# A change to a kernel

A Trainium2 kernel in raw Bass. Each change is traced through the code before it is run; then its result is given, and at the end why.

## The inputs

From the reference program:

~~~python
kernel_name = 'mk_flamingo_gated_d2_seqx_r4_598e35'
~~~

The reference program's inputs, by name, type and shape:

~~~text
x: float32 [8, 112, 256]
ctx_1024: float32 [8, 375, 256]
g_xattn: float32 [2]
g_ffn: float32 [2]
L0_ffn_w1: float32 [1024, 256]
L0_ffn_conv_w: float32 [1024, 1, 3]
L0_ffn_conv_b: float32 [1024]
L0_ffn_w2: float32 [256, 1024]
L1_xattn_Wq: float32 [256, 256]
L1_xattn_bq: float32 [256]
L1_xattn_Wk: float32 [256, 256]
L1_xattn_bk: float32 [256]
L1_xattn_Wv: float32 [256, 256]
L1_xattn_bv: float32 [256]
L1_xattn_Wo: float32 [256, 256]
L1_xattn_bo: float32 [256]
L1_ffn_input_patterns: float32 [2048, 256]
L1_ffn_process_input_weights: float32 [1024, 2048]
L1_ffn_process_values: float32 [1024, 128]
L1_ffn_output_input_weights: float32 [2048, 128]
L1_ffn_output_patterns: float32 [2048, 256]
~~~

## The kernel

This version passes the check below. Parts that the changes do not touch are left out, as marked.

~~~python
import numpy as np
import concourse.bass as bass
from concourse import mybir
from contextlib import ExitStack
F32, BF16, I32 = mybir.dt.float32, mybir.dt.bfloat16, mybir.dt.int32
ALU = mybir.AluOpType
ACT = mybir.ActivationFunctionType
AX = mybir.AxisListType
B, S, D, SC = 8, 112, 256, 375
DH = D // 128
KB, RB = 8, 47
SH = S // 2
# ... lines 13 to 16 left out
HID, HT = 1024, 8
NH, HD = 16, 16
# ... lines 19 to 25 left out
UP0 = 3
# ... lines 27 to 31 left out
HB = B // 2
# ... lines 33 to 35 left out
NI, NP, NO, DPV = 2048, 1024, 2048, 128
NIT, NPT, NOT = NI // 128, NP // 128, NO // 128
BIG = 1.0e30
MAGIC = 12582912.0
TOK = B * S
# ... lines 41 to 43 left out
        self.name, self.banks, self.nth, self.nth_drain, self.before = name, banks, nth, nth_drain, before
# ... lines 45 to 50 left out
    def add(self, name, *banks):
        before = []
        for b in banks:
            if self.last[b] is not None and self.last[b] not in before:
                before.append(self.last[b])
        self.uses[banks[0]] += 1
        if (name if isinstance(name, str) else name[0]) not in SIGNALLED_BY_RESULT:
            self.drains[banks[0]] += 1
        g = Group(name, banks, self.uses[banks[0]], self.drains[banks[0]], before)
        for b in banks:
            self.last[b] = g
        self.groups[name] = g
    def __getitem__(self, name):
        return self.groups[name]
def plan_psum():
    p = PsumPlan(8)
    n = [0]
    def ring(name, banks=tuple(range(8))):
        p.add(name, banks[n[0] % len(banks)])
        n[0] += 1
    for b in range(2):
        for h in range(DH):
            ring(("ctxT", b, h))
    for half in range(2):
        for h in range(DH):
            ring(("lnT0", h, half))
    for b in range(B):
        ring(("aaT", b))
        if b + 2 < B:
            for h in range(DH):
                ring(("ctxT", b + 2, h))
        ring(("dist", b))
    for half in range(2):
        for k in range(KB):
            ring(("skew", half, k))
    for m in range(DW):
        ring(("dwave", m))
    for w in range(4):
        ring(("attnWT", w))
    ring("wsum")
    ring("bo")
    for b in range(B):
        for c in range(KCH):
            ring(("V", b, c))
# ... lines 95 to 99 left out
        for h in range(2):
            p.add(("ternT", w, h), 2 * w + h)
    for j in range(7, -1, -1):
        p.add(("path", j), (6, 7)[j % 2])
    n[0] = 0
    for b in range(B):
        ring(("expand", b))
    for half in range(2):
# ... lines 108 to 119 stand in the diff
    for pair in range(HB):
        p.add(("ffn_down", pair), pair)
    for half in range(2):
        for h in range(DH):
            p.add(("lnT2", h, half), 4 + 2 * half + h)
        for t in range(2):
# ... lines 126 to 153 left out
    for m in range(NOT // 4):
        p.add(("oiwT", m), 4 + m)
    n[0] = 0
    for p_ in range(NPT):
        for m in range(NIT // 4):
            ring(("piwT", p_, m), (0, 1, 2, 3))
    for k in range(3):
# ... lines 161 to 164 left out
        p.add(("selT", k), 7)
        if k == 0:
            p.add(("process", 0), 0)
            p.add(("process", 1), 1)
            p.add(("processT", 0), 2)
            p.add(("processT", 1), 3)
            p.add("pmaxT", 0)
# ... lines 172 to 177 stand in the diff
        p.add(("spread", b), b % 4)
    return p
def build_program(nc, x_in, ctx_in, g_xattn, g_ffn, w1_in, conv_w, conv_b, w2_in,
                  wq_in, bq_in, wk_in, bk_in, wv_in, bv_in, wo_in, bo_in,
                  pat_in, piw_in, pval_in, oiw_in, opat_in, out, key_parts, keys):
    plan = plan_psum()
    ctx = ExitStack()
    with ctx:
        class Region:
            def __init__(self, start):
                self.at = start
            def take(self, name, shape, dt=F32):
                size = int(np.prod(shape[1:])) * (2 if dt == BF16 else 4)
                h = nc.alloc_sbuf_tensor_at(name, list(shape), dt, offset=self.at)
                self.at += (size + 31) // 32 * 32
                return h
        top = (nc.sbuf_base + 63) // 64 * 64
        ra = Region(top)
        ident = ra.take("ident", [128, 128])
        identb = ra.take("identb", [128, 128], BF16)
        ones = ra.take("ones", [128, 128])
        same = [ra.take(f"same{n}", [B * n, B * n], BF16) for n in (NIT, NPT)]
        under = [ra.take(f"under{n}", [B * n, B * n], BF16) for n in (NIT, NPT)]
# ... lines 201 to 236 left out
        cb = ra.take("cb", [128, HT])
        cws = ra.take("cws", [128, HT, 3])
# ... lines 239 to 277 left out
        rz.at = max(rz.at, c0 + 4 * 2 * B * ROWS)
# ... lines 279 to 290 left out
        rd = Region(max(rx.at, rn0.at, r_at + 4 * B * CT * S))
        turn = [rd.take(f"turn{d}", [128, 128]) for d in range(2)]
        meet = [rd.take(f"meet{d}", [128, KB, 128]) for d in range(2)]
        scratch = Region(rw.at + 4 * CT * B * D)
# ... lines 295 to 309 left out
        assert scratch.at <= last_stack + 2 * NH * SC
        rf = Region(c0)
        hs = rf.take("hs", [128, HT, TOK])
        q2_at = rf.at
        ln1 = rf.take("ln1", [S, B, D])
        qx = rf.take("qx", [S, B, D], BF16)
        qxT = rf.take("qxT", [128, DH, TOK], BF16)
        sxbc_at = rf.at
# ... lines 318 to 323 stand in the diff
        assert q2_at + 2 * HT * TOK <= sxbc_at
        rt = Region(c0)
        exps = Region(rt.at)
        ln2 = rt.take("ln2", [S, B, D])
        ln2T = rt.take("ln2T", [128, DH, TOK])
        E = exps.take("E", [KC, 6, 4 * S])
        rt.at = max(rt.at, exps.at)
        queries_at = rt.at
        qx32 = rt.take("qx32", [128, 2, TOK])
        after_queries = rt.at
# ... lines 334 to 341 left out
        loads = Region(max(rd.at, rf.at) - 4 * (NIT * D + NOT * DPV + NOT * D + NPT * DPV))
        assert rt.at <= loads.at
        patT = Region(last_stack).take("patT", [128, DH, NI])
        ln3 = Region(exps.at).take("ln3", [S, HB, D])
# ... lines 346 to 349 left out
        r1 = Region(after_queries)
        ln3T = [ln3Ta, r1.take("ln3Tb", [128, DH, HB * S])]
        oiwT = r1.take("oiwT", [128, NO])
        acts = [acts0] + [r1.take(f"acts{k + 1}", [128, B * n]) for k, n in enumerate((NPT, NOT))]
        aT = r1.take("aT", [128, 128])
        key = r1.take("key", [128, 128], I32)
        sgn = r1.take("sgn", [128, 128], I32)
        khi = r1.take("khi", [128, 128])
        klo = r1.take("klo", [128, 128])
        kval = r1.take("kval", [128, 128])
        picked = kval
        below = r1.take("below", [128, max(NCAND), 128], BF16)
        most = r1.take("most", [128, max(NCAND)])
        cand = r1.take("cand", [128, max(NCAND)])
        nextb = r1.take("nextb", [128, max(NCAND)])
        cnt = r1.take("cnt", [128, 8], BF16)
        reached = r1.take("reached", [128, max(NCAND)])
        nsel = r1.take("nsel", [128, 1])
        bound = r1.take("bound", [128, 1])
        eq = r1.take("eq", [128, 128])
        gt = r1.take("gt", [128, 128])
        tie = r1.take("tie", [128, 2], BF16)
        need = r1.take("need", [128, 1])
        incl = r1.take("incl", [128, 128])
        sel = r1.take("sel", [128, 128])
        repr32 = r1.take("repr32", [128, NIT, 32])
        pact = r1.take("pact", [128, NP])
        praw = r1.take("praw", [128, B * NPT])
        batch_of = r1.take("batch_of", [128, B])
        esel = r1.take("esel", [128, B * NPT])
# ... lines 380 to 386 stand in the diff
        patn = loads.take("patn", [128, NIT, D])
        oiwn = loads.take("oiwn", [128, NOT, DPV])
        opat = loads.take("opat", [128, NOT, D])
        pval = loads.take("pval", [128, NPT, DPV])
        assert max(rd.at, rf.at, loads.at) <= nc.sbuf_usable_end, (rd.at, rf.at, nc.sbuf_usable_end)
        psum = ctx.enter_context(nc.psum_tensor("ps", [128, 8, 512], F32))
        ps = [psum[:, i, :] for i in range(8)]
        def sem(name):
            return ctx.enter_context(nc.semaphore(name))
        filled = [sem(f"filled{i}") for i in range(8)]
        drained = [sem(f"drained{i}") for i in range(8)]
        def fill(ins, name):
            ins.then_inc(filled[plan[name].banks[0]], 1)
        def drain(ins, name):
            ins.then_inc(drained[plan[name].banks[0]], 1)
        def wait_filled(eng, name):
            g = plan[name]
            eng.wait_ge(filled[g.banks[0]], g.nth)
        def wait_drained(eng, name):
            kind = name if isinstance(name, str) else name[0]
            if kind == "expand":
                eng.wait_ge(x_ready, name[1] + 1)
            elif kind == "ffn_down":
                eng.wait_ge(x_ready, B + 2 * name[1] + 2)
            elif kind == "wo":
                eng.wait_ge(x_ready, 2 * B + name[1] + 1)
            elif kind == "spread":
                eng.wait_ge(x_ready, 3 * B + name[1] + 1)
            elif kind == "pattern":
                eng.wait_ge(gel_ready, name[1] + 1)
            elif kind == "output":
                eng.wait_ge(acts_ready, 3)
            else:
                g = plan[name]
                eng.wait_ge(drained[g.banks[0]], g.nth_drain)
        def claim(eng, name):
            for g in plan[name].before:
                wait_drained(eng, g.name)
        def bank(name):
            return ps[plan[name].banks[0]]
        def bankb(name):
            return ps[plan[name].banks[0]][:, :].bitcast(BF16)
        names = ("x",) + tuple(f"ctx{b}" for b in range(B)) + ("again", "ones_k", "attnW", "ffnW", "small", "biasT", "pat", "oiw",
                 "opat", "pval", "piw0", "piw1")
# ... lines 431 to 444 stand in the diff
        keys_stored = [sem(f"keys_stored{i}") for i in range(4)]
        keys_loaded = [sem(f"keys_loaded{i}") for i in range(2)]
        stack_loaded = [sem(f"stack_loaded{i}") for i in range(3)]
        def counter(eng, s):
            n = [0]
            def did(ins):
                n[0] += 1
                ins.then_inc(s, 1)
                return n[0]
            def settle(upto=None):
                eng.wait_ge(s, n[0] if upto is None else upto)
# ... lines 456 to 461 left out
        def cells(t, n):
            return t[:, 0:B * n].rearrange("p (b n) -> p b n", b=B)
# ... lines 464 to 478 left out
        def _(sp):
            sp.dma_start(x[:, :, :], x_in.rearrange("b s d -> s b d")).then_inc(loaded["x"], 16)
            for b in range(B):
                sp.dma_start(ctxP[:, 0:2, b, :], ctx_in[b, 0:256, :].rearrange("(c p) d -> p c d", p=128)
                             ).then_inc(loaded[f"ctx{b}"], 16)
                sp.dma_start(ctxP[:, 2, b, :], ctx_in[b, ROW0[2]:SC, :]).then_inc(loaded[f"ctx{b}"], 16)
            for i, w in enumerate((wq_in, wk_in, wv_in, wo_in)):
                sp.dma_start(wnat[:, i, :, :], w.rearrange("(c p) d -> p c d", p=128)).then_inc(loaded["attnW"], 16)
            sp.dma_start(w1n[:, :].rearrange("p (c d) -> p c d", c=HT),
                         w1_in.rearrange("(c p) d -> p c d", p=128)).then_inc(loaded["ffnW"], 16)
            sp.dma_start(w2n[:, :].rearrange("p (c d) -> p c d", c=2),
                         w2_in.rearrange("(c p) d -> p c d", p=128)).then_inc(loaded["ffnW"], 16)
            sp.dma_start(cw[:, :, :], conv_w.rearrange("(c p) o k -> p c (o k)", p=128)).then_inc(loaded["small"], 16)
            sp.dma_start(cb[:, :], conv_b.rearrange("(c p) -> p c", p=128),
                         allow_slow_non_contiguous=True).then_inc(loaded["small"], 16)
            sp.dma_start(bor[0:1, :], bo_in.rearrange("(o d) -> o d", o=1)).then_inc(loaded["small"], 16)
            for i, g in enumerate((g_xattn, g_ffn)):
                sp.dma_start(gates[:, 2 * i:2 * i + 2],
                             g.rearrange("(o d) -> o d", o=1).broadcast_to([128, 2])).then_inc(loaded["small"], 16)
            for dst, src in ((bqT, bq_in), (bkT, bk_in), (bvT, bv_in)):
                sp.dma_start(dst[:, :], src.rearrange("(t p) -> p t", p=128),
                             allow_slow_non_contiguous=True).then_inc(loaded["biasT"], 16)
# ... lines 501 to 506 left out
            for kt in range(CT):
                for g in range(2):
                    row = RB * (2 * kt + g)
                    n = min(64, SC - row)
                    sp.dma_start(ctx_again[64 * g:64 * g + n, kt, :, :],
                                 ctx_in[:, row:row + n, :].rearrange("b r d -> r b d")).then_inc(loaded["again"], 16)
                    if n < 64:
                        sp.dma_start(ctx_again[64 * g + n:64 * g + 64, kt, :, :],
                                     ctx_in[:, 0:64 - n, :].rearrange("b r d -> r b d")).then_inc(loaded["again"], 16)
# ... lines 516 to 539 left out
            for b in range(3):
                sp.dma_start(ks[SR:SR + 3, b, :, :], onesb[0:3, :].unsqueeze(1).broadcast_to([3, NH, SC])
                             ).then_inc(loaded["ones_k"], 16)
# ... lines 543 to 550 left out
            for b in range(3, B):
                wait_filled(sp, ("scoreT", 4 * b - 9, KCH - 1))
                load_stack(b)
                if b == 4:
                    sp.wait_ge(x_ready, 2 * B)
                    sp.dma_start(patn[:, :, :], pat_in.rearrange("(c p) d -> p c d", p=128)).then_inc(loaded["pat"], 16)
                if b == 6:
                    sp.dma_start(oiwn[:, :, :], oiw_in.rearrange("(c p) d -> p c d", p=128)).then_inc(loaded["oiw"], 16)
            sp.dma_start(opat[:, :, :], opat_in.rearrange("(c p) d -> p c d", p=128)).then_inc(loaded["opat"], 16)
            sp.dma_start(pval[:, :, :], pval_in.rearrange("(c p) d -> p c d", p=128)).then_inc(loaded["pval"], 16)
            sp.wait_ge(x_ready, 3 * B)
            for i in range(NPT):
                if i >= 2:
                    wait_filled(sp, ("piwT", i - 2, NIT // 4 - 1))
                sp.dma_start(piw[:, i % 2, :], piw_in[128 * i:128 * (i + 1), :]).then_inc(loaded[f"piw{i % 2}"], 16)
# ... lines 566 to 570 left out
        def _(pool):
# ... lines 572 to 642 left out
            pool.memset(hand(UU[:, 0, 1:2], [[PW, T], [2, RB]]), 1.0).then_inc(uu_ready, 1)
# ... lines 644 to 652 left out
            for d in range(2):
                for k in range(KB):
                    for at in (64 * d + k, 64 - 64 * d + KB - 1 - k):
                        did(pool.tensor_copy(hand(meet[d][:, k, at:at + 1], [[KB, B]]),
                                             hand(turn[d][:, at:at + 1], [[KB, B]])))
# ... lines 658 to 671 left out
                settle()
                did(pool.tensor_tensor(x32, x32, part[:, :, 0, :], ALU.subtract))
                settle()
                did(pool.tensor_copy(part[:, :, 1, :], x32))
                settle()
                pool.tensor_tensor(part[:, :, 2, :], x32, part[:, :, 1, :], ALU.subtract).then_inc(k_split, 1)
# ... lines 678 to 688 stand in the diff
                pool.tensor_tensor(x[:, b, :], x[:, b, :], gbo[:, :], ALU.add).then_inc(bias_added, 1)
            pool.wait_ge(q_split, 4)
            for b in range(4, B):
                split_keys(b)
        @block.vector
        def _(dve):
            did, settle = counter(dve, vec)
            tt, ts, stt = dve.tensor_tensor, dve.tensor_scalar, dve.scalar_tensor_tensor
# ... lines 697 to 700 left out
            def layernorm(src, dst):
# ... lines 702 to 708 left out
                did(dve.reciprocal(rstd[:, :], sd[:, :]))
# ... lines 710 to 712 left out
            def normalise(b, src, dst):
                ts(dst, src[:, b, :], mv[:, b, 0:1], rstd[:, b:b + 1], ALU.subtract, ALU.mult).then_inc(ln_ready, 1)
# ... lines 715 to 721 left out
            def scale(n, half):
# ... lines 723 to 726 left out
                if n < 3:
                    stt(nmr[:, some], mv[:, some, 0], -1.0, rstd[:, some], ALU.mult, ALU.mult).then_inc(norm_ready, 1)
# ... lines 729 to 749 left out
            dve.wait_ge(loaded["x"], 16)
# ... lines 751 to 761 left out
            for half in range(2):
                for h in range(DH):
                    nm = ("lnT0", h, half)
                    wait_filled(dve, nm)
                    drain(ts(ln0T[:, h, 448 * half:448 * half + 448], bank(nm)[:, 0:448], -2.0, None, ALU.mult), nm)
            context_columns(1)
            for b in range(B):
# ... lines 769 to 774 left out
                drain(ts(dist[:, b, 0:SC], bank(nm)[0:S, 0:SC], bb[:, b:b + 1], 0.0, ALU.add, ALU.max), nm)
# ... lines 776 to 797 left out
            dve.wait_ge(uu_ready, 1)
# ... lines 799 to 833 left out
            for t in range(T):
# ... lines 835 to 845 left out
                if t == 16:
                    wait_filled(dve, "wsum")
                    drain(ts(wmean[:, :], bank("wsum")[:, 0:2], 1.0 / (HID * D), 1e-5, ALU.mult, ALU.max), "wsum")
                    wait_drained(dve, "wsum")
                    dve.reciprocal(winv[:, :], wmean[:, :]).then_inc(winv_ready, 1)
# ... lines 851 to 864 left out
            drain(tt(total[:, :], cross[:, :], hand(bank("joinG")[:, RB:RB + 1], [[-1, RB]]), ALU.add), "joinG")
# ... lines 866 to 900 left out
            dve.wait_ge(loaded["small"], 80)
# ... lines 902 to 906 left out
            def quant_scales(half):
# ... lines 908 to 912 left out
                ts(sx[:, some], am[:, some], 1.0 / 127.0, None, ALU.mult).then_inc(sx_ready, 1)
# ... lines 914 to 916 left out
            def quantise(half):
                for b in range(HB * half, HB * half + HB):
                    ts(ln1[:, b, :], ln1[:, b, :], asc[:, b:b + 1], MAGIC, ALU.mult, ALU.add).then_inc(rounded, 1)
            for b in range(B):
                nm = ("expand", b)
                wait_filled(dve, nm)
                stt(x[:, b, :], bank(nm)[0:S, 0:D], tg[0:S, 0:1], x[:, b, :], ALU.mult, ALU.add).then_inc(x_ready, 1)
# ... lines 924 to 927 left out
                if b == HB + 1:
                    scale(1, 0)
# ... lines 930 to 935 left out
            scale(1, 1)
# ... lines 937 to 942 left out
            did(dve.memset(hb[:, :, :, 0:1], 0.0))
            did(dve.memset(hb[:, :, :, S + 1:S + 2], 0.0))
            def scale_rows(half):
                nm = ("sxbc", half)
                wait_filled(dve, nm)
                drain(dve.tensor_copy(sxbc[:, 448 * half:448 * half + 448], bank(nm)[:, 0:448]), nm)
                wait_drained(dve, nm)
            def dequantise(c, half):
# ... lines 951 to 958 stand in the diff
                         ALU.mult), nm)
            scale_rows(0)
            for c in range(UP0):
                dequantise(c, 0)
            scale_rows(1)
            for c in range(HT + 3):
                if c < HT:
                    for half in range(0 if c >= UP0 else 1, 2):
# ... lines 967 to 975 stand in the diff
                    pair = hs[:, e:e + 2, :].rearrange("p c t -> p t c")
                    if e == 0:
                        ins = dve.tensor_reduce(hmax[:, :], pair, AX.X, ALU.max, apply_absolute_value=True)
                    else:
                        did(dve.tensor_reduce(hmax2[:, :], pair, AX.X, ALU.max, apply_absolute_value=True))
                        settle()
                        dve.wait_ge(hmax_part, e // 2)
                        ins = tt(hmax[:, :], hmax[:, :], hmax2[:, :], ALU.max)
                    ins.then_inc(hmax_part, 1)
# ... lines 985 to 991 left out
            did(ts(am[:, :], am[:, :], 1e-5, None, ALU.max))
            settle()
            did(dve.reciprocal(ari[:, :], am[:, :]))
            settle()
            ts(asc[:, :], ari[:, :], 127.0, None, ALU.mult).then_inc(s2_ready, 1)
            did(ts(sx[:, :], am[:, :], 1.0 / 127.0, wmean[0:S, 1:2], ALU.mult, ALU.mult))
            settle()
            did(ts(sx[:, :], sx[:, :], tg[0:S, 2:3], None, ALU.mult))
            def halves(t):
                return t.rearrange("p (k t) -> p k t", k=2)
            def round_hidden(c):
                if c < HT - 1:
                    dve.wait_ge(scaled, c + 1)
                else:
                    wait_drained(dve, "s2bc")
                ts(q2[:, c, :], hs[:, c, :], MAGIC, MAGIC, ALU.add, ALU.subtract).then_inc(q2_ready, 1)
            wait_filled(dve, "s2bc")
            for c in range(HT):
                ins = tt(halves(hs[:, c, :]), halves(hs[:, c, :]), psum[:, 6:8, 0:448], ALU.mult)
                if c < HT - 1:
                    ins.then_inc(scaled, 1)
# ... lines 1013 to 1034 left out
            for half in range(2):
                for t in range(2):
# ... lines 1037 to 1042 left out
                    tt(qp[:, t, 2, cols], qx32[:, t, cols], qp[:, t, 1, cols], ALU.subtract).then_inc(q_split, 1)
# ... lines 1044 to 1050 left out
            for f in range(-LAG, 4 * B + 4):
                b, t = f // 4 - 1, f % 4
                u = f + LAG
                for i in range(4):
# ... lines 1055 to 1059 left out
                    if i == 1 and b >= 0 and t == 1:
# ... lines 1061 to 1065 left out
                        drain(tt(o[:, :, :], pvt[:, :, 0:HD], rs[:, :].unsqueeze(2).broadcast_to([S, NH, HD]),
                                 ALU.mult), nm)
                    if i == 1 and b >= 0 and t == 3:
                        nm = ("wo", b)
                        wait_filled(dve, nm)
                        dve.wait_ge(bias_added, b + 1)
# ... lines 1072 to 1099 left out
                if u < 4 * B and u % 4 == 3:
# ... lines 1101 to 1109 left out
                    tt(part[:, :, 2], negm[:, :], part[:, :, 1], ALU.subtract).then_inc(neg_ready, 1)
                    dve.wait_ge(neg_ready, u // 4 + 1)
# ... lines 1112 to 1126 left out
            ts(acts[0][:, :], acts[0][:, :], 1.0 / S, 0.0, ALU.mult, ALU.add).then_inc(acts_ready, 1)
            def largest(k, lanes, keep):
# ... lines 1129 to 1155 left out
                ts(v["cand"], steps[min(k, 1)][0:lanes, 0, :], -32768.0, None, ALU.add).then_inc(cand_ready, 1)
                dve.wait_ge(cand_ready, ROUNDS_BEFORE[k] + 1)
                val = v["khi"]
                for r in range(2 * ROUNDS[k]):
                    q = r % ROUNDS[k]
                    last = q == ROUNDS[k] - 1
                    if r == ROUNDS[k]:
# ... lines 1163 to 1168 left out
                        dve.tensor_copy(v["cand"], steps[min(k, 1)][0:lanes, 0, :]).then_inc(cand_ready, 1)
                        dve.wait_ge(cand_ready, ROUNDS_BEFORE[k] + r + 1)
# ... lines 1171 to 1185 left out
                    drain(stt(reached[0:lanes, 0:tests], bank(nm)[0:lanes, 0:tests], 1.0, most[0:lanes, 0:tests],
# ... lines 1187 to 1190 left out
                    if not last:
                        stt(v["cand"], v["nsel"].broadcast_to([lanes, NCAND[k]]), step, v["nextb"],
                            ALU.mult, ALU.add).then_inc(cand_ready, 1)
# ... lines 1194 to 1196 left out
                    else:
                        dve.wait_ge(cand_ready, ROUNDS_BEFORE[k] + r + 2)
# ... lines 1199 to 1207 left out
                drain(ts(v["need"], bank(nm)[0:lanes, 0:1], -1.0, keep + 0.5, ALU.mult, ALU.add), nm)
                settle()
                wait_drained(dve, nm)
                did(stt(v["incl"], v["incl"], v["need"], v["eq"], ALU.is_lt, ALU.mult))
                settle()
                if k == 1:
                    tt(v["sel"], v["incl"], v["gt"], ALU.add).then_inc(sel_ready, 1)
                else:
                    did(tt(v["sel"], v["incl"], v["gt"], ALU.add))
                    settle()
                    tt(picked[0:lanes, :], v["sel"], aT[0:lanes, :], ALU.mult).then_inc(sel_ready, 1)
            largest(0, B * NIT, NI // 8)
            nm = ("selT", 0)
            wait_filled(dve, nm)
            drain(dve.tensor_copy(repr32[:, :, 0:B], bank(nm)[:, 0:B * NIT].rearrange("p (b n) -> p n b", b=B)), nm)
            for h in range(2):
                nm = ("processT", h)
                wait_filled(dve, nm)
                ins = dve.tensor_reduce(cells(praw, NPT)[:, :, 4 * h:4 * h + 4].rearrange("p b n -> p n b"),
# ... lines 1227 to 1230 left out
            dve.tensor_reduce(pmx[:, :], cells(acts[1], NPT), AX.X, ALU.max).then_inc(pmx_ready, 1)
# ... lines 1232 to 1234 left out
            ts(pmd[:, :], ident[0:B, 0:B], pm8[:, 0:1], None, ALU.mult).then_inc(pmd_ready, 1)
            wait_filled(dve, "pmaxb")
            drain(tt(cells(esel, NPT), cells(acts[1], NPT),
                     bank("pmaxb")[:, 0:B].unsqueeze(2).broadcast_to([128, B, NPT]), ALU.subtract), "pmaxb")
            largest(1, B * NPT, NP // 8)
            nm = ("selT", 1)
            wait_filled(dve, nm)
# ... lines 1242 to 1250 stand in the diff
            drain(dve.tensor_copy(repr32[:, :, 0:B], bank(nm)[:, 0:B * NOT].rearrange("p (b n) -> p n b", b=B)), nm)
            wait_filled(dve, "final")
            drain(dve.tensor_copy(fin[:, :], bank("final")[:, 0:D]), "final")
            for b in range(B):
                nm = ("spread", b)
                wait_filled(dve, nm)
                stt(x[:, b, :], bank(nm)[0:S, 0:D], tg[0:S, 3:4], x[:, b, :], ALU.mult, ALU.add).then_inc(x_ready, 1)
        @block.scalar
        def _(act):
            did, settle = counter(act, scl)
            fn = act.activation
            def root():
                act.wait_ge(var_ready, 1)
                fn(sd[:, :], mv[:, :, 1], ACT.Sqrt, bias=eps[0:S, 0:1]).then_inc(sd_ready, 1)
            def half_root(n, half):
                act.wait_ge(var_ready, 2 * n + half)
                fn(sd[:, HB * half:HB * half + HB], mv[:, HB * half:HB * half + HB, 1], ACT.Sqrt,
                   bias=eps[0:S, 0:1]).then_inc(sd_ready, 1)
            def normalise(n, dst, half, count):
                act.wait_ge(norm_ready, 2 * (n - 1) + half + 1)
                for b in range(HB * half, HB * half + count):
                    fn(dst[:, b, :], x[:, b, :], ACT.Identity, bias=nmr[:, b:b + 1], scale=rstd[:, b:b + 1]
# ... lines 1273 to 1279 left out
            def squares(b):
                act.wait_ge(loaded[f"ctx{b}"], 32)
# ... lines 1282 to 1287 left out
            def square_rows(b):
                nm = ("aaT", b)
                wait_filled(act, nm)
                drain(fn(aaT[:, b, :], bankb(nm)[0:3 * KCH, 0:128], ACT.Copy), nm)
# ... lines 1292 to 1323 left out
            for i, dst in enumerate((wqT, wkT, wvT, woT)):
                nm = ("attnWT", i)
                wait_filled(act, nm)
                drain(fn(dst[:, :, :].rearrange("p h d -> p (h d)"), bank(nm)[:, :], ACT.Copy), nm)
            act.wait_ge(loaded["ffnW"], 32)
            did(fn(tern[0][:, :], w1n[:, :], ACT.Abs, accum_out=wabs[:, 0:1]))
            fn(tern[1][:, :], w2n[:, :], ACT.Abs, accum_out=wabs[:, 1:2]).then_inc(wabs_ready, 1)
            act.wait_ge(loaded["small"], 80)
# ... lines 1332 to 1334 left out
            drain(fn(gbo[:, :], bank("bo")[0:S, 0:D], ACT.Identity, scale=tg[0:S, 1:2]), "bo")
# ... lines 1336 to 1342 left out
            act.wait_ge(loaded["biasT"], 48)
            for u in range(2 * B):
# ... lines 1345 to 1348 left out
                drain(fn(kx[:, u % 4, :], bank(nm)[:, 0:SC], ACT.Identity, bias=bkT[:, u // B:u // B + 1]), nm)
# ... lines 1350 to 1352 left out
            for i, w in enumerate((w1n, w2n)):
                settle()
                fn(tern[i][:, :], w[:, :], ACT.Sign, bias=no_magic[:, 0:1]).then_inc(tern_ready, 1)
            for w in range(2):
                for h in range(2):
                    nm = ("ternT", w, h)
                    wait_filled(act, nm)
                    if w == 0:
                        drain(fn(w1T[:, h, :], bankb(nm), ACT.Copy), nm)
                    else:
                        drain(fn(w2T[:, 4 * h:4 * h + 4, :].rearrange("p c d -> p (c d)"), bankb(nm), ACT.Copy), nm)
            did(fn(bqs[:, :], bqT[:, :], ACT.Copy, scale=HD ** -0.5))
            for j in range(7, -2, -1):
                t0, t1 = (8 * j + 2, min(8 * j + 10, T)) if j >= 0 else (0, 2)
                act.wait_ge(traced, T - t0)
                fn(turned[0:64, t0:t1, :], hand(PR[0:64, t0, 2 * RB + 1:2 * RB + 2], [[PW, t1 - t0], [-2, RB]]),
                   ACT.Copy).then_inc(turned_ready, 1)
# ... lines 1370 to 1373 left out
                for d in range(2):
                    for kt in range(CT):
                        placed = path_columns(j + 1, d, kt, lambda out, src: fn(out, src, ACT.Copy))
# ... lines 1377 to 1384 left out
            def whole(half):
                for b in range(HB * half, HB * half + HB):
                    act.wait_ge(rounded, b + 1)
                    fn(qx[:, b, :], ln1[:, b, :], ACT.Identity, bias=no_magic[0:S, 0:1]).then_inc(qx_ready, 1)
            def whole_columns(half):
                for h in range(DH):
                    nm = ("qxT", h, half)
                    wait_filled(act, nm)
                    drain(fn(qxT[:, h, 448 * half:448 * half + 448], bankb(nm)[:, 0:448], ACT.Copy), nm)
            normalise(1, ln1, 1, 2)
            whole(0)
# ... lines 1396 to 1415 stand in the diff
                did(fn(hs[:, c, :], hs[:, c, :], ACT.Identity, bias=magic[:, 0:1]))
                settle()
                fn(q2[:, c, :], hs[:, c, :], ACT.Identity, bias=no_magic[:, 0:1]).then_inc(q2_act, 1)
            def norm_columns(half):
                for h in range(DH):
                    nm = ("lnT2", h, half)
                    wait_filled(act, nm)
                    drain(fn(ln2T[:, h, 448 * half:448 * half + 448], bank(nm)[:, 0:448], ACT.Copy), nm)
            def query_columns(half):
                for t in range(2):
# ... lines 1426 to 1428 left out
                    did(fn(qx32[:, t, cols], bank(nm)[:, 0:448], ACT.Identity, bias=bqs[:, t:t + 1], scale=HD ** -0.5))
                    drain(fn(qp[:, t, 0, cols], bank(nm)[:, 0:448], ACT.Identity, bias=bqs[:, t:t + 1],
                             scale=HD ** -0.5), nm)
# ... lines 1432 to 1445 left out
            def tokens(h, half):
                nm = ("lnT3", h, half)
                wait_filled(act, nm)
                drain(fn(ln3T[half][:, h, :], bank(nm)[:, 0:448], ACT.Copy), nm)
            for f in range(-LAG - 1, 4 * B + 4):
# ... lines 1451 to 1458 left out
                for c in range(KCH):
                    if c == 1 and b >= 0 and t == 2:
                        nm = ("oT", b)
                        wait_filled(act, nm)
                        drain(fn(oT[:, :, :].rearrange("p h s -> p (h s)"), bank(nm)[:, 0:DH * S], ACT.Copy), nm)
# ... lines 1464 to 1475 left out
                if b >= 0 and t == 0:
                    nm = ("pv", b)
                    wait_filled(act, nm)
                    drain(fn(pvs[:, :], bank(nm)[:, 0:4 * S], ACT.Copy), nm)
# ... lines 1480 to 1488 left out
            for m in range(NOT // 4):
                nm = ("oiwT", m)
                wait_filled(act, nm)
                drain(fn(oiwT[:, 512 * m:512 * m + 512], bank(nm)[:, :], ACT.Copy), nm)
            def signs(k, r):
# ... lines 1494 to 1496 left out
                act.wait_ge(cand_ready, ROUNDS_BEFORE[k] + r + 1)
# ... lines 1498 to 1504 left out
                ins.then_inc(signs_ready, 1)
# ... lines 1506 to 1512 left out
            for h in range(2):
                nm = ("process", h)
                wait_filled(act, nm)
                drain(fn(pact[:, 512 * h:512 * h + 512], bank(nm)[:, :], ACT.Copy), nm)
# ... lines 1517 to 1521 left out
            fn(esel[:, :], esel[:, :], ACT.Exp).then_inc(pexp_ready, 1)
# ... lines 1523 to 1532 left out
        def _(pe):
            mm, tr = pe.matmul, pe.transpose
# ... lines 1535 to 1557 left out
            def context_transposes(b):
                pe.wait_ge(loaded[f"ctx{b}"], 32)
# ... lines 1560 to 1605 left out
            pe.wait_ge(loaded["attnW"], 64)
# ... lines 1607 to 1617 left out
            pe.wait_ge(loaded["small"], 80)
            claim(pe, "bo")
            mm(bank("bo")[0:S, 0:D], ones[0:1, 0:S], bor[0:1, :], start=True, stop=False)
            pe.wait_ge(loaded["biasT"], 48)
# ... lines 1622 to 1663 left out
            def traced_rows(nm, tau, t, d, odd):
                at = 64 * (tau % 8) + 32 * d
# ... lines 1666 to 1686 left out
            pe.wait_ge(loaded["again"], 16 * (2 * CT + 1))
            for b in range(B):
                nm = ("expand", b)
                claim(pe, nm)
                for kt in range(CT):
                    ins = mm(bank(nm)[0:S, 0:D], path[:, b, kt, :], ctx_again[:, kt, b, :], start=(kt == 0),
                             stop=(kt == CT - 1))
                fill(ins, nm)
            def token_rows(name, at, half, cols):
                for i in range(4):
                    b = 4 * half + i
                    ins = mm(at[:, S * i:S * i + S], cols[:, b:b + 1].broadcast_to([S, 128]), ident[0:S, 0:S],
                             start=True, stop=True)
                return ins
            def ffn_up(c, half):
                nm = ("ffn_up", c, half)
                claim(pe, nm)
                for h in range(DH):
                    ins = mm(bank(nm)[:, 0:448], w1T[:, h, 128 * c:128 * c + 128],
                             qxT[:, h, 448 * half:448 * half + 448], start=(h == 0), stop=(h == DH - 1))
                fill(ins, nm)
            for half in range(2):
                pe.wait_ge(qx_ready, HB * half + HB)
                for h in range(DH):
                    nm = ("qxT", h, half)
                    claim(pe, nm)
                    for i in range(4):
                        ins = tr(bankb(nm)[:, S * i:S * i + S], qx[:, 4 * half + i, 128 * h:128 * h + 128],
                                 identb[0:S, 0:S])
                    fill(ins, nm)
                nm = ("sxbc", half)
                claim(pe, nm)
                pe.wait_ge(sx_ready, half + 1)
                fill(token_rows("sxbc", bank(nm), half, sx), nm)
                for h in range(DH):
                    wait_drained(pe, ("qxT", h, half))
# ... lines 1723 to 1731 stand in the diff
                claim(pe, nm)
                for i in range(4):
                    b = 4 * half + i
                    ins = tr(bank(nm)[0:S, 128 * i:128 * i + 128], hmax[:, S * b:S * b + S], ident[:, :])
                fill(ins, nm)
            pe.wait_ge(s2_ready, 1)
            claim(pe, "s2bc")
            for half in range(2):
                ins = token_rows("s2bc", psum[:, 6 + half, :], half, asc)
            fill(ins, "s2bc")
            for c in range(HT):
                if c in ACT_ROUNDS:
                    pe.wait_ge(q2_act, ACT_ROUNDS.index(c) + 1)
                else:
                    pe.wait_ge(q2_ready, c + 1 - len([e for e in ACT_ROUNDS if e < c]))
                for b in range(B):
# ... lines 1748 to 1750 left out
                    ins = mm(bank(nm)[0:S, D * (b % 2):D * (b % 2) + D], q2[:, c, S * b:S * b + S], w2T[:, c, :],
                             start=(c == 0 and b % 2 == 0), stop=(c == HT - 1 and b % 2 == 1))
                    if c == HT - 1 and b % 2:
                        fill(ins, nm)
            for half in range(2):
# ... lines 1756 to 1758 left out
                for t in range(2):
                    nm = ("qT", t, half)
                    claim(pe, nm)
                    for h in range(DH):
                        ins = mm(bank(nm)[:, 0:448], wqT[:, h, 128 * t:128 * t + 128],
                                 ln2T[:, h, 448 * half:448 * half + 448], start=(h == 0), stop=(h == DH - 1))
                    fill(ins, nm)
            def queries(u):
# ... lines 1767 to 1769 left out
                pe.wait_ge(q_split, 2 * (u // (2 * B)) + tile + 1)
# ... lines 1771 to 1814 left out
            def maxima(f):
                nm = ("negT", f)
                claim(pe, nm)
                pe.wait_ge(neg_ready, f // 4 + 1)
# ... lines 1819 to 1846 left out
            pe.wait_ge(loaded["ones_k"], 48)
            queries(0)
            for f in range(-LAG, 4 * B + 4):
# ... lines 1850 to 1897 left out
                if f == FREE + 1:
                    pe.wait_ge(loaded["pat"], 16)
# ... lines 1900 to 1910 left out
            pe.wait_ge(loaded["oiw"], 16)
# ... lines 1912 to 1924 left out
            def count(k, r):
# ... lines 1926 to 1930 left out
                if k:
                    if r % ROUNDS[k] == ROUNDS[k] - 1:
                        m = 1
                    else:
                        pe.wait_ge(signs_ready, 2 * (ROUNDS[k] - 1) * (k - 1) + r - r // ROUNDS[k] + 1)
                fill(mm(bank(nm)[0:n, 0:m], same[k % 2][:, :], cnt[0:n, 0:m], start=True, stop=True), nm)
            def ties(k):
# ... lines 1938 to 1941 left out
                mm(bank(nm)[0:n, 0:1], same[k % 2][:, :], tie[0:n, 0:1], start=True, stop=False)
                fill(mm(bank(nm)[0:n, 0:1], under[k % 2][:, :], tie[0:n, 1:2], start=False, stop=True), nm)
            def sel_transpose(k):
                nm = ("selT", k)
                n = lanes_of(k)
                claim(pe, nm)
                pe.wait_ge(sel_ready, k + 1)
                src = sel if k == 1 else picked
                fill(tr(bank(nm)[:, 0:n], src[0:n, :], ident[0:n, 0:n]), nm)
            act_transpose(0)
            for i in range(NPT):
                pe.wait_ge(loaded[f"piw{i % 2}"], 16 * (i // 2 + 1))
                for m in range(NIT // 4):
                    nm = ("piwT", i, m)
                    claim(pe, nm)
                    for e in range(4):
                        c = 4 * m + e
                        ins = tr(bank(nm)[:, 128 * e:128 * e + 128], piw[:, i % 2, 128 * c:128 * c + 128],
                                 ident[:, :])
                    fill(ins, nm)
# ... lines 1962 to 1972 stand in the diff
                for c in range(NIT):
                    g = c % 4
                    ins = mm(bank(nm)[32 * g:32 * g + 32, :], repr32[:, c, :], piwT[:, c, 512 * h:512 * h + 512],
                             start=(c < 4), stop=(c >= NIT - 4))
                fill(ins, nm)
            for h in range(2):
# ... lines 1979 to 1981 left out
                for i in range(4):
                    ins = tr(bank(nm)[:, 128 * i:128 * i + 128], pact[:, 512 * h + 128 * i:512 * h + 128 * i + 128],
                             ident[:, :])
# ... lines 1985 to 1987 left out
            fill(tr(bank("pmaxT")[0:B, 0:128], pmx[:, :], ident[:, :]), "pmaxT")
            claim(pe, "pmaxb")
            pe.wait_ge(pmd_ready, 1)
            fill(mm(bank("pmaxb")[:, 0:B], ones[0:B, :], pmd[:, :], start=True, stop=True), "pmaxb")
            act_transpose(1)
# ... lines 1993 to 2013 stand in the diff
            fill(ins, "output")
            act_transpose(2)
            for r in range(2 * ROUNDS[2]):
                count(2, r)
            ties(2)
            sel_transpose(2)
            wait_drained(pe, ("selT", 2))
            claim(pe, "final")
            pe.wait_ge(loaded["opat"], 16)
            for i in range(NOT):
                g = i % 4
                ins = mm(bank("final")[32 * g:32 * g + 32, 0:D], repr32[:, i, :], opat[:, i, :], start=(i < 4),
                         stop=(i >= NOT - 4))
            fill(ins, "final")
            wait_drained(pe, "final")
            for b in range(B):
                nm = ("spread", b)
                claim(pe, nm)
                fill(mm(bank(nm)[0:S, 0:D], batch_of[:, b:b + 1].broadcast_to([128, S]), fin[:, :], start=True,
# ... lines 2033 to 2051 left out
~~~

## The check

Each version is built for the chip and then run in the instruction-level simulator with its race detector on. The run must end, and the outputs must be finite and agree with the reference within bounds. A version can fail by a data race, a semaphore race, a deadlock, NaN or inf, wrong values, a read of memory that it has not written, or a refusal by the build. The simulator fills memory that was never written with NaN and refuses most reads of bytes that still belong to an earlier tile.

## Change 1, to the kernel above

~~~diff
--- before.py
+++ after.py
@@ -108,12 +108,16 @@
         for h in range(DH):
             ring(("qxT", h, half))
         ring(("sxbc", half))
-        if half == 0:
-            for c in range(UP0):
-                ring(("ffn_up", c, 0))
+    n[0] = 0
+    for half in range(2):
+        for c in range(UP0):
+            ring(("ffn_up", c, half), (4, 5, 6, 7))
     for c in range(HT):
-        for half in range(0 if c >= UP0 else 1, 2):
-            ring(("ffn_up", c, half))
+        p.add(("taps", c), 2 * (c % 2), 2 * (c % 2) + 1)
+        if c + UP0 < HT:
+            for half in range(2):
+                ring(("ffn_up", c + UP0, half), (4, 5, 6, 7))
+    n[0] = 0
     for half in range(2):
         ring(("hmaxT", half))
     p.add("s2bc", 6, 7)
@@ -172,6 +176,7 @@
             p.add("pmaxb", 1)
         elif k == 1:
             p.add("aggr", 2)
+            p.add("aggT", 1)
             p.add("output", 3)
     p.add("final", 0)
     for b in range(B):
@@ -318,6 +323,7 @@
         sxbc = rf.take("sxbc", [128, TOK])
         hb = rf.take("hb", [128, 3, B, S + 2])
         ct0 = rf.take("ct0", [128, 3, TOK])
+        dg = rf.take("dg", [128, 3, 2, 128])
         hmax = rf.take("hmax", [128, TOK])
         hmax2 = rf.take("hmax2", [128, TOK])
         q2 = Region(q2_at).take("q2", [128, HT, TOK], BF16)
@@ -380,7 +386,8 @@
         pmx = r1.take("pmx", [128, B])
         pm8 = r1.take("pm8", [B, 1])
         pmd = r1.take("pmd", [B, B])
-        agr = r1.take("agr", [128, B])
+        agr = r1.take("agr", [B, 1])
+        agg8 = r1.take("agg8", [B, DPV])
         agg = r1.take("agg", [128, B])
         fin = r1.take("fin", [128, D])
         assert r1.at <= loads.at, (r1.at - c0, loads.at - c0)
@@ -431,14 +438,14 @@
         loaded = {n: sem(f"loaded_{n}") for n in names}
         (consts_ready, stored, tg_ready, var_ready, sd_ready, ln_ready, bb_ready, aa_ready,
          wabs_ready, winv_ready, tern_ready, ones_v_ready, wave, traced, turned_ready, meet_ready, aa_split, iota_ready, rooted, pad_ready, x_ready,
-         qx_ready, sx_ready, left_done, scaled, norm_ready, q2_act, uu_ready, rounded, bias_added, cand_ready,
-         signs_ready, ct0_ready, conv_done, silu_done, s2_ready, q2_ready, hmax_part,
+         qx_ready, sx_ready, scaled, norm_ready, q2_act, uu_ready, rounded, bias_added, cand_ready,
+         signs_ready, dg_ready, silu_done, s2_ready, q2_ready, hmax_part,
          neg_ready, q_split, k_split, pv_part, cnt_ready, tie_ready, sel_ready,
          gel_ready, gel_used, acts_ready, pmx_ready, pmd_ready, pexp_ready, vec, scl, pol) = [sem(n) for n in (
              "consts_ready stored tg_ready var_ready sd_ready ln_ready bb_ready aa_ready "
              "wabs_ready winv_ready tern_ready ones_v_ready wave traced turned_ready meet_ready aa_split iota_ready rooted pad_ready x_ready qx_ready "
-             "sx_ready left_done scaled norm_ready q2_act uu_ready rounded bias_added cand_ready signs_ready "
-             "ct0_ready conv_done silu_done s2_ready q2_ready hmax_part neg_ready q_split "
+             "sx_ready scaled norm_ready q2_act uu_ready rounded bias_added cand_ready signs_ready "
+             "dg_ready silu_done s2_ready q2_ready hmax_part neg_ready q_split "
              "k_split pv_part cnt_ready tie_ready sel_ready gel_ready gel_used acts_ready "
              "pmx_ready pmd_ready pexp_ready vec scl pol").split()]
         parts_stored = [sem(f"parts_stored{i}") for i in range(2)]
@@ -678,11 +685,6 @@
             wait_drained(pool, ("path", 0))
             for b in range(4):
                 split_keys(b)
-            for c in range(HT):
-                acc = ct0[:, c % 3, :].rearrange("p (b s) -> p b s", b=B)
-                pool.wait_ge(ct0_ready, c + 1)
-                left = hs[:, c, :].rearrange("p (b s) -> p b s", b=B)
-                pool.tensor_tensor(acc, acc, left, ALU.add).then_inc(left_done, 1)
             wait_drained(pool, "bo")
             pool.wait_ge(ln_ready, 3 * B)
             for b in range(B):
@@ -951,8 +953,7 @@
                 nm = ("ffn_up", c, half)
                 wait_filled(dve, nm)
                 if c >= 3:
-                    dve.wait_ge(left_done, c - 2)
-                    dve.wait_ge(conv_done, c - 2)
+                    wait_drained(dve, ("taps", c - 3))
                 drain(tt(hb[:, c % 3, 4 * half:4 * half + 4, 1:S + 1],
                          bank(nm)[:, 0:448].rearrange("p (b s) -> p b s", b=4),
                          sxbc[:, 448 * half:448 * half + 448].rearrange("p (b s) -> p b s", b=4),
@@ -967,9 +968,15 @@
                         dequantise(c, half)
                 if 2 <= c < HT + 2:
                     e = c - 2
-                    acc = ct0[:, e % 3, :].rearrange("p (b s) -> p b s", b=B)
-                    dve.wait_ge(left_done, e + 1)
-                    stt(acc, hb[:, e % 3, :, 2:S + 2], cws[:, e, 2:3], acc, ALU.mult, ALU.add).then_inc(conv_done, 1)
+                    nm = ("taps", e)
+                    if e >= 3:
+                        dve.wait_ge(silu_done, e - 2)
+                    wait_filled(dve, nm)
+                    at = 2 * (e % 2)
+                    four = hb[:, e % 3, :, 1:S + 1].rearrange("p (k b) s -> p k b s", k=2)
+                    drain(stt(ct0[:, e % 3, :].rearrange("p (k b s) -> p k b s", k=2, b=HB), four, cws[:, e, 1:2],
+                              psum[:, at:at + 2, 0:448].rearrange("p k (b s) -> p k b s", b=HB),
+                              ALU.mult, ALU.add), nm)
                 if c >= 4 and c % 2 == 0:
                     e = c - 4
                     dve.wait_ge(silu_done, e + 2)
@@ -1242,9 +1249,11 @@
             dve.wait_ge(pexp_ready, 1)
             drain(tt(esel[:, :], esel[:, :], bank(nm)[:, 0:B * NPT], ALU.mult), nm)
             wait_filled(dve, "aggr")
-            did(dve.reciprocal(agr[:, :], bank("aggr")[:, B:2 * B]))
-            settle()
-            drain(tt(agg[:, :], bank("aggr")[:, 0:B], agr[:, :], ALU.mult), "aggr")
+            did(dve.reciprocal(agr[:, :], bank("aggr")[0:B, DPV:DPV + 1]))
+            settle()
+            drain(ts(agg8[:, :], bank("aggr")[0:B, 0:DPV], agr[:, 0:1], None, ALU.mult), "aggr")
+            wait_filled(dve, "aggT")
+            drain(dve.tensor_copy(agg[:, :], bank("aggT")[:, 0:B]), "aggT")
             largest(2, B * NOT, NO // 8)
             nm = ("selT", 2)
             wait_filled(dve, nm)
@@ -1396,20 +1405,21 @@
             whole_columns(0)
             whole(1)
             whole_columns(1)
-            for c in range(HT + 2):
-                if c < HT:
-                    wait_drained(act, ("ffn_up", c, 1))
-                    wait_drained(act, ("ffn_up", c, 0))
-                    if c >= 3:
-                        act.wait_ge(silu_done, c - 2)
-                    did(fn(ct0[:, c % 3, :].rearrange("p (b s) -> p b s", b=B), hb[:, c % 3, :, 1:S + 1], ACT.Identity,
-                           bias=cb[:, c:c + 1], scale=cws[:, c, 1:2]))
-                    settle()
-                    fn(hs[:, c, :].rearrange("p (b s) -> p b s", b=B), hb[:, c % 3, :, 0:S], ACT.Copy,
-                       scale=cws[:, c, 0:1]).then_inc(ct0_ready, 1)
-                if c >= 2:
-                    act.wait_ge(conv_done, c - 1)
-                    fn(hs[:, c - 2, :], ct0[:, (c - 2) % 3, :], ACT.Silu).then_inc(silu_done, 1)
+            def spread_taps(c):
+                if c >= 3:
+                    wait_filled(act, ("taps", c - 3))
+                for k in range(2):
+                    ins = fn(dg[:, c % 3, k, :], ident[:, :], ACT.Copy, scale=cws[:, c, 2 * k:2 * k + 1])
+                    if k == 0:
+                        did(ins)
+                ins.then_inc(dg_ready, 1)
+            for c in range(3):
+                spread_taps(c)
+            for c in range(HT):
+                wait_drained(act, ("taps", c))
+                fn(hs[:, c, :], ct0[:, c % 3, :], ACT.Silu, bias=cb[:, c:c + 1]).then_inc(silu_done, 1)
+                if c + 3 < HT:
+                    spread_taps(c + 3)
             load_table(ACT.Sqrt)
             for c in ACT_ROUNDS:
                 act.wait_ge(scaled, c + 1)
@@ -1723,9 +1733,24 @@
                 if half == 0:
                     for c in range(UP0):
                         ffn_up(c, 0)
+            def outer_taps(c):
+                nm = ("taps", c)
+                claim(pe, nm)
+                pe.wait_ge(dg_ready, c + 1)
+                for half in range(2):
+                    wait_drained(pe, ("ffn_up", c, half))
+                    for k in range(2):
+                        ins = mm(psum[:, 2 * (c % 2) + half, 0:448], dg[:, c % 3, k, :],
+                                 hb[:, c % 3, HB * half:HB * half + HB, 2 * k:2 * k + S],
+                                 start=(k == 0), stop=(k == 1))
+                fill(ins, nm)
+            for c in range(UP0):
+                ffn_up(c, 1)
             for c in range(HT):
-                for half in range(0 if c >= UP0 else 1, 2):
-                    ffn_up(c, half)
+                outer_taps(c)
+                if c + UP0 < HT:
+                    for half in range(2):
+                        ffn_up(c + UP0, half)
             pe.wait_ge(hmax_part, HT // 2)
             for half in range(2):
                 nm = ("hmaxT", half)
@@ -1962,11 +1987,11 @@
                 for r in (2 * i, 2 * i + 1):
                     count(0, r)
             ties(0)
-            sel_transpose(0)
-            wait_drained(pe, ("selT", 0))
             for i in range(NPT):
                 for m in range(NIT // 4):
                     wait_drained(pe, ("piwT", i, m))
+            sel_transpose(0)
+            wait_drained(pe, ("selT", 0))
             for h in range(2):
                 nm = ("process", h)
                 claim(pe, nm)
@@ -1993,21 +2018,22 @@
             for r in range(2 * ROUNDS[1]):
                 count(1, r)
             ties(1)
+            pe.wait_ge(loaded["pval"], 16)
+            for m in range(NOT // 4):
+                wait_drained(pe, ("oiwT", m))
             sel_transpose(1)
             claim(pe, "aggr")
             wait_drained(pe, ("selT", 1))
-            pe.wait_ge(loaded["pval"], 16)
             for i in range(NPT):
-                mm(bank("aggr")[:, 0:B], pval[:, i, :], cells(esel, NPT)[:, :, i], start=(i == 0),
-                   stop=(i == NPT - 1))
-            for i in range(NPT):
-                ins = mm(bank("aggr")[:, B:2 * B], ones[:, :], cells(esel, NPT)[:, :, i], start=(i == 0),
+                mm(bank("aggr")[0:B, 0:DPV], cells(esel, NPT)[:, :, i], pval[:, i, :], start=(i == 0), stop=False)
+                ins = mm(bank("aggr")[0:B, DPV:DPV + 1], cells(esel, NPT)[:, :, i], ones[:, 0:1], start=False,
                          stop=(i == NPT - 1))
             fill(ins, "aggr")
+            claim(pe, "aggT")
+            wait_drained(pe, "aggr")
+            fill(tr(bank("aggT")[:, 0:B], agg8[:, :], ident[0:B, 0:B]), "aggT")
             claim(pe, "output")
-            wait_drained(pe, "aggr")
-            for m in range(NOT // 4):
-                wait_drained(pe, ("oiwT", m))
+            wait_drained(pe, "aggT")
             for i in range(NOT):
                 ins = mm(bank("output")[:, B * i:B * i + B], oiwT[:, 128 * i:128 * i + 128], agg[:, :], start=True,
                          stop=True)
~~~

### Trace

1. Hunks in order.
 - Plan: `ffn_up` leaves the eight-bank ring and goes to banks 4..7 after both halves of `qxT`/`sxbc`. New `("taps", c)` takes banks 0,1 or 2,3. `n[0]` is reset before `hmaxT`.
 - Plan: new `"aggT"` on bank 1.
 - SBUF: `dg` [128,3,2,128]; `agr` becomes [B,1]; `agg8` is new.
 - Semaphores: `left_done`, `ct0_ready`, `conv_done` go; `dg_ready` comes.
 - Pool: the left-tap add loop is removed.
 - Vector: the `hb` reuse wait becomes `taps`; the middle tap is added to PSUM; `aggr` is normalised and `aggT` copied.
 - Scalar: `spread_taps` builds diagonals; Silu reads `ct0` with bias `cb`.
 - Tensor: `outer_taps` added; `ffn_up` loops reordered; `sel_transpose` waits moved; `aggr` transposed in form; `aggT` added.

2. Bank numbers of the first plan hunk. The printed lines before it are `n[0] = 0`, then `ring(("expand", b))` for eight b: banks 0..7, n = 8. The default ring is `tuple(range(8))`.
 - half 0: `qxT(0,0)` n=8 bank 0; `qxT(1,0)` n=9 bank 1; `sxbc 0` n=10 bank 2.
 - half 1: `qxT(0,1)` n=11 bank 3; `qxT(1,1)` n=12 bank 4; `sxbc 1` n=13 bank 5.
 - After `n[0] = 0`: `ffn_up(0,0)` bank 4, `(1,0)` 5, `(2,0)` 6, `(0,1)` 7, `(1,1)` 4, `(2,1)` 5.
 In the old plan the three half-0 `ffn_up` groups were planned between the two halves, on banks 3,4,5, and half 1 of `qxT` took 6 and 7.

3. Does the tensor queue issue in this plan order? `add` sets `before` from `self.last[b]`, so `ffn_up(0,0)` on bank 4 has `before = [("qxT", 1, 1)]`, and `ffn_up(1,0)` on bank 5 has `("sxbc", 1)`. The tensor code keeps, inside `for half in range(2)`, the context lines `if half == 0: for c in range(UP0): ffn_up(c, 0)`. So the queue's order is `qxT(*,0)`, `sxbc 0`, `ffn_up(0..2, 0)`, and only then `qxT(*,1)`. The plan and the issue order disagree.

4. What the claim waits on. `ffn_up` starts with `claim(pe, nm)`, which calls `wait_drained(pe, ("qxT", 1, 1))`. Kind `qxT` is none of the special names, so it is `wait_ge(drained[4], N)`, N being the drain number of `qxT(1,1)` on bank 4. Earlier bank-4 groups give at most N-1. The Nth increment is in `whole_columns(1)`: `wait_filled(act, nm)` then `drain(fn(qxT[...]))`. That `wait_filled` needs `filled[4]` to reach the fill number of `qxT(1,1)`.

5. Can anything else supply that fill? `fill` on `qxT(1,1)` stands in the half = 1 trip of the tensor loop, behind the blocked `ffn_up(0,0)` in one instruction stream. `ffn_up(0,0)` itself would add to `filled[4]`, but its matmuls come after the claim. The vector drain of `ffn_up(0,0)` needs the same fill. The `expand` group on bank 4 is signalled by `x_ready` and adds nothing to `drained[4]`. The cycle closes: tensor waits on scalar, scalar waits on tensor. No increment can break it, on any schedule.

6. Remaining places: taps over banks. `taps 0` on 0,1 claims `qxT(0,0)`→bank 0 and `qxT(1,0)`→bank 1; `taps 1` on 2,3 claims `sxbc 0` and `qxT(0,1)`. Those are all issued earlier. `taps 2` claims `taps 0`, whose drain is the vector `stt`. The output is 448 fp32 in each of two banks, each with `start=(k == 0)`, so the `first_mm` clear stays per bank.

7. `hb` and `dg` reuse. `dequantise(3, *)` waits drained `taps 0`, which follows the tensor reads and is the vector's own read of slot 0. In the vector loop the c=2 trip drains `taps 0` before c=3 asks for it. `spread_taps(3)` waits filled `taps 0`, so slot 0 of `dg` is free. `ct0` slot reuse: `if e >= 3: dve.wait_ge(silu_done, e - 2)`, value 1 at e=3, matches Silu of c=0.

8. Arithmetic. Taps `k=0` reads `hb` from 0 with weight 0 and `k=1` from 2 with weight 2; the centre `1:S+1` uses weight 1; the bias moved to Silu. That is the same convolution. The removed Pool loop took only `ct0_ready` waits with it, and its `left_done` readers are gone too.

9. `aggr`. The first matmul, `start=True`, clears the bank bits of quadrant 0; column 128 then has a clear bit, so `start=False` overwrites it at i=0 and adds afterwards. This matches what the Trainium skill states in "PSUM — Partial Sum Buffer". `agg8` [8,128] transposed by `ident[0:B, 0:B]` gives [128,8]; the `aggT` claim on bank 1 comes after `pmaxb` or a later group in a partly unseen list. The moved `piwT` and `oiwT` waits are on drains already due from scalar.

10. Space: `dg` adds 3072 bytes to `rf`, and `agg8` about 0.5 KiB to `r1`. The region bases are partly left out, so no total can be formed.

11. Weighing. The later pieces hold together as far as printed. The certain event is step 5: before any up projection, the tensor queue waits for a drain of `qxT(1,1)`, which it can only cause itself afterwards. The forecast is a hang, with no earlier fault seen.

Verdict before the run: it deadlocks (chance of passing: 4 in 100).

### Result

The version deadlocked.

~~~text
DeadlockException: Deadlock detected!
simulate(): machine quiescent with 41 timeline(s) still parked — deadlock:
  core 0 I-1917: parked on SemWait { wait: SyncWait { sync_type: semaphore, id: 104, ant_name: Some("filled4"), wait_mode: sem_ge_imm, wait_value: Some(15), wait_reg: None }, receive_overhead_ns: 7 }
  core 0 I-369: parked on SemWait { wait: SyncWait { sync_type: semaphore, id: 175, ant_name: Some("k_split"), wait_mode: sem_ge_imm, wait_value: Some(5), wait_reg: None }, receive_overhead_ns: 0 }
  core 0 I-3725: parked on SemWait { wait: SyncWait { sync_type: semaphore, id: 103, ant_name: Some("filled3"), wait_mode: sem_ge_imm, wait_value: Some(18), wait_reg: None }, receive_overhead_ns: 8 }
[cut]
~~~

## Trying a fix

Steps 3 to 5 found it. The `filled3` wait for 18 and `filled4` wait for 15 are likely Scalar on `qxT(0,1)` and Vector on `ffn_up(0,0)`, both behind Tensor's claim; `k_split` 5 is downstream. The list is cut. Moving only Tensor's calls would block on undrained `sxbc 1`.

~~~diff
--- before.py
+++ after.py
@@ -109,8 +109,10 @@
             ring(("qxT", h, half))
         ring(("sxbc", half))
-    n[0] = 0
-    for half in range(2):
-        for c in range(UP0):
-            ring(("ffn_up", c, half), (4, 5, 6, 7))
+        if half == 0:
+            for c in range(UP0):
+                p.add(("ffn_up", c, 0), 4 + c)
+    n[0] = UP0
+    for c in range(UP0):
+        ring(("ffn_up", c, 1), (4, 5, 6, 7))
     for c in range(HT):
         p.add(("taps", c), 2 * (c % 2), 2 * (c % 2) + 1)
~~~

The plan now follows Tensor's issue order. `ffn_up(0..2, 0)` claims only `expand` groups; `qxT(1,1)` and `sxbc 1` then claim `ffn_up(0,0)` and `ffn_up(1,0)`, which Vector drains before `scale_rows(1)`. The ring resumes at bank 7 and stays clear of the `taps` banks. Remaining risks are the space and lifetime of `dg` over left-out regions, and the untried late `aggr` path. The printed waits there hold, so passing is more likely than not. Chance of passing: 77 in 100.

The patched version passed the check.

The run confirms that the patch removes the deadlock and that no second fault hid behind it in this check; the patched version was not run on a chip. It cures the fault and leaves the diagonal taps and the `aggr` rewrite in place. It adds an order that the plan before the change did not have: `qxT(1,1)` and `sxbc 1` now wait for Vector to drain `ffn_up(0,0)` and `ffn_up(1,0)`. No other printed place shows the slip.

## Why change 1 failed

The rule comes from the code: `add` builds `before` from plan order, so on each bank the plan must list groups in the order in which Tensor issues them. Before the change the half-0 `ffn_up` groups stood between the two halves in the plan, as issued, and that protected these lines. The waits are real semaphore waits in engine streams, so a chip would hang too (not run).

The trace in hindsight. Steps 3 to 5 decided the case, and they hold. One point was left short: Scalar needs the fill of `qxT(0,1)` on bank 3 before it reaches the bank-4 wait of step 4. The `aggT` claim of step 9 and the space of step 10 rested on left-out lines. The build reached simulation, so the space total fits, and the patched version keeps the `taps`, `dg`, `aggr` and `aggT` code, which settles those doubts for the check only.

To carry over. When a static bank plan is reordered or its rings are narrowed, list for each bank the planned groups beside the order in which the tensor queue issues them, and check that no claim names a group issued later on the same queue.
